# A change to a kernel

A Trainium2 kernel in raw Bass. Each change is traced through the code before it is run; then its result is given, and at the end why.

## The inputs

From the reference program:

~~~python
kernel_name = 'mk_vit_tower_cls_d2_tok_img1024_r4_653138'
~~~

The reference program's inputs, by name, type and shape:

~~~text
x: float32 [32, 3, 96, 96]
cls_tok: float32 [1, 1, 256]
L0_tok_cls_token: float32 [1, 1, 256]
L0_tok_cls_pos_embedding: float32 [1, 1, 256]
L0_tok_ln1_g: float32 [768]
L0_tok_ln1_b: float32 [768]
L0_tok_W: float32 [768, 256]
L0_tok_bias: float32 [256]
L0_tok_ln2_g: float32 [256]
L0_tok_ln2_b: float32 [256]
L0_attn_w_qkv: float32 [384, 256]
L0_attn_w_proj: float32 [256, 256]
L0_attn_q_gain: float32 [16]
L0_ffn_gate_w: float32 [8, 256]
L0_ffn_shared_gate: float32 [512, 256]
L0_ffn_shared_up: float32 [512, 256]
L0_ffn_shared_down: float32 [256, 512]
L0_ffn_r_gate: float32 [8, 512, 256]
L0_ffn_r_up: float32 [8, 512, 256]
L0_ffn_r_down: float32 [8, 256, 512]
L1_attn_wq: float32 [256, 256]
L1_attn_bq: float32 [256]
L1_attn_wk: float32 [256, 256]
L1_attn_bk: float32 [256]
L1_attn_wv: float32 [256, 256]
L1_attn_bv: float32 [256]
L1_attn_wo: float32 [256, 256]
L1_attn_bo: float32 [256]
L1_ffn_qweights: int32 [6, 256, 256]
L1_ffn_scales: float32 [6, 256, 16]
L1_ffn_biases: float32 [6, 256]
L1_ffn_lora_a: float32 [6, 32, 256]
L1_ffn_lora_b: float32 [6, 256, 32]
L1_ffn_ln_gamma: float32 [3, 256]
L1_ffn_ln_beta: float32 [3, 256]
~~~

## The kernel

This version passes the check below. Parts that the changes do not touch are left out, as marked.

~~~python
from contextlib import ExitStack
import numpy as np
import concourse.bass as bass
from concourse import mybir
ALU = mybir.AluOpType
ACT = mybir.ActivationFunctionType
AX = mybir.AxisListType
F32 = mybir.dt.float32
BF16 = mybir.dt.bfloat16
I32 = mybir.dt.int32
U32 = mybir.dt.uint32
P = 128
IMAGES = 32
GRID = 6
PATCHES = GRID * GRID
SEQ = PATCHES + 2
D = 256
KD = D // P
PATCH_DIM = 3 * 16 * 16
KP = PATCH_DIM // P
TOKENS = SEQ * IMAGES
NT = (TOKENS + P - 1) // P
PATCH_TILES = PATCHES * IMAGES // P
PADDED = NT * P
POS_TILE = P // IMAGES
HEADS, KV_HEADS, HD = 16, 4, 16
# ... lines 27 to 32 left out
EXPERTS = 8
EXPERT_COLS = 2 * KD * F + KF * D
SLOT_TILES = (PADDED - EXPERTS) // P + EXPERTS
FFN_BLOCKS = 3
LORA = 32
ROUND = 1.5 * 2.0 ** 23
LN_EPS = 1e-5
F32_EPS = float(np.finfo(np.float32).eps)
def constants():
# ... lines 42 to 56 left out
    ident = np.eye(P)
    upper = (np.arange(P)[:, None] < np.arange(P)[None]).astype(np.float32)
    ones = np.ones((P, P))
    half = np.arange(P) // KEYPAD
    den = np.concatenate([np.repeat((half == i)[:, None], HD, 1) for i in range(2)], 1)
    left8 = np.tile(EXPERTS - np.arange(EXPERTS), (P, 1))
    below = np.tile((np.arange(EXPERTS)[None, :] < np.arange(EXPERTS)[:, None]).reshape(1, -1), (P, 1))
# ... lines 64 to 70 stand in the diff
        cols.append(a)
        where[name] = (at, a.shape[1])
        at += a.shape[1]
    c["tables"] = np.concatenate(cols, 1)
    s = seq[::IMAGES][:SEQ]
# ... lines 76 to 83 left out
class Signal:
    CREDIT = 2
    def __init__(self, nc, ctx, name, after=None, count=0):
        self.sem = after.sem if after else ctx.enter_context(nc.semaphore(name))
        self.start = after.start + count if after else self.CREDIT
    def done(self, tile):
        return tile + 1 + self.start
    def free(self, tile, depth=2):
        return tile + 1 + self.start - depth
class Transfers:
    def __init__(self, nc, ctx, name):
        self.sem = ctx.enter_context(nc.semaphore(name))
    def done(self, n):
        return 16 * n + 32
class Load:
    def __init__(self, nc, ctx, name, transfers):
        self.sem, self.all = ctx.enter_context(nc.semaphore("loaded_" + name)), 16 * transfers
class Steps:
    def __init__(self, nc, ctx, name):
        self.sem = ctx.enter_context(nc.semaphore(name))
        self.base, self.k, self.total, self.looping = 0, 0, 0, False
    def loop(self, first, steps):
        self.total += self.k
        self.first, self.steps, self.k, self.looping = first, steps, 0, True
    def turn(self, j):
        if self.looping:
            self.base, self.k = self.total + (j - self.first) * self.steps, 0
    def close(self, turns):
        assert self.k == self.steps, (self.k, self.steps)
        self.total += turns * self.steps
        self.base, self.k, self.looping = self.total, 0, False
    def one(self):
        self.k += 1
        return 1
    def sofar(self):
        return self.base + self.k
def tower(nc, ins, out):
    ctx = ExitStack()
    with ctx:
        def sb(name, shape, dt=F32):
            return ctx.enter_context(nc.sbuf_tensor(name, shape, dt))
# ... lines 125 to 134 stand in the diff
            transfers.append(s)
            return s
        def signal(name, after=None, count=0):
            s = Signal(nc, ctx, name, after, count)
            if after is None:
                signals.append(s)
            return s
        def view(region, at, *shape):
            n = int(np.prod(shape))
            letters = "abcd"[:len(shape)]
            ap = region[:, at:at + n]
            if len(shape) == 1:
                return ap
            return ap.rearrange(f"p ({' '.join(letters)}) -> p {' '.join(letters)}", **dict(zip(letters, shape)))
        psum = ctx.enter_context(nc.psum_tensor("psum", [P, 8, 512], F32))
        tab = sb("tab", [P, TABLES["tables"].shape[1]])
        def table(name):
            a, n = WHERE[name]
            return tab[:, a:a + n]
        rot = table("rot").rearrange("p (t c d) -> p t c d", t=NT, c=2)
        ident, upper, ones = table("ident"), table("upper"), table("ones")
        den_ones, left8 = table("den"), table("left8")
# ... lines 157 to 162 stand in the diff
        ownb = sb("ownb", [P, 8 * IMAGES], BF16)
        identb = sb("identb", [P, P], BF16)
        h = sb("h", [P, NT, D])
        hst = sb("hst", [P, NT, 2])
        rstd = sb("rstd", [P, NT])
        var_eps = sb("var_eps", [P, NT])
        minus_half = sb("minus_half", [P, 32])
        bn6 = sb("bn6", [P, 2, 2, 6])
        hst6 = sb("hst6", [P, NT, 6])
        gate = sb("gate", [P, 1])
        zeros = sb("zeros", [P, D])
        front = sb("front", [P, PATCH_TILES * PATCH_DIM + PATCH_TILES * D + KP * D])
# ... lines 175 to 183 left out
        ring = sb("ring", [P, 5632])
# ... lines 185 to 188 left out
        moved = view(front, 0, NT, D)
# ... lines 190 to 340 left out
        rstd_ready = [signal(f"rstd_ready{i}") for i in range(5)]
        def rows_ready(dve, step, n):
            dve.wait_ge(step.sem, step.sofar())
            nc.vector.memset(gate[:, :], 0.0)
            for t in range(NT):
                nc.vector.bn_aggr(hst[:, t, :], hst6[:, t, :]).then_inc(step.sem, step.one())
            dve.wait_ge(step.sem, step.sofar())
            nc.vector.tensor_scalar(var_eps[:, :], hst[:, :, 1], LN_EPS, None, ALU.add).then_inc(hst_ready[n].sem, 1)
        def rows_rstd(pool, n):
            pool.wait_ge(hst_ready[n].sem, hst_ready[n].done(0))
            nc.gpsimd.tensor_tensor(rstd[:, :], var_eps[:, :], minus_half[:, 0:NT], ALU.pow).then_inc(rstd_ready[n].sem, 1)
# ... lines 352 to 411 left out
            def turn(j, us):
                n = len(us)
                pool.wait_ge(tok_stats.sem, tok_stats.done(j))
                nc.gpsimd.tensor_tensor(tok_rstd[:, 0:n], tok_var[:, 0:n], minus_half[:, 0:n], ALU.pow).then_inc(tok_rstd_ready.sem, 1)
                pool.wait_ge(tok_stats2.sem, tok_stats2.done(j))
                nc.gpsimd.tensor_tensor(tok_rstd2[:, 0:n], tok_var2[:, 0:n], minus_half[:, 0:n], ALU.pow).then_inc(tok_rstd2_ready.sem, 1)
# ... lines 418 to 443 left out
            def turn(j, us):
                for u in us:
                    t = 2 * j + u
                    act.wait_ge(tok_turned.sem, tok_turned.done(t))
                    act.wait_ge(tok_projected.sem, tok_projected.free(t))
                    nc.scalar.copy(tok_xT[u][:, 0:4, :], psum[:, 2 * u, :])
                    nc.scalar.copy(tok_xT[u][:, 4:KP, :], psum[:, 2 * u + 1, 0:2 * P]).then_inc(tok_xT_ready.sem, 1)
# ... lines 451 to 532 left out
    minus_half[:, 0:1].rearrange("p (a o) -> p a o", o=1).to_broadcast((P, 2, HK)), ALU.pow).then_inc(qkv_rs_ready.sem, 1)
# ... lines 534 to 765 left out
        MOE_CHUNKS = [(a, min(2 * P, TOKENS - a)) for a in range(0, TOKENS, 2 * P)]
        MOE_EARLY = 3
        SHARED_EARLY = 2 * MOE_EARLY
        GROUPS = 2 * len(MOE_CHUNKS) + SLOT_TILES
# ... lines 770 to 794 left out
        moe_normed, moe_turned, moe_xT_ready = Count("moe_normed"), Count("moe_turned"), Count("moe_xT_ready")
        moe_logits, moe_top_ready, moe_tanh = Count("moe_logits"), Count("moe_top_ready"), Count("moe_tanh")
        moe_score_ready, moe_scaled = Count("moe_score_ready"), Count("moe_scaled")
        upto_ready, ranked, slots_ready = Count("upto_ready"), Count("ranked"), Count("slots_ready")
        experts_of_ready = Count("experts_of_ready")
        gate_done, up_done, silu_done, hidden_done = Count("gate_done"), Count("up_done"), Count("silu_done"), Count("hidden_done")
        sh_down, sh_added = Count("sh_down"), Count("sh_added")
        sl_turned, sl_xT_ready = Count("sl_turned"), Count("sl_xT_ready")
        sl_hidden_turned, sl_hT_ready = Count("sl_hidden_turned"), Count("sl_hT_ready")
        sl_down, sl_y_ready = Count("sl_down"), Count("sl_y_ready")
        rows_moved = sem("rows_moved")
        rows_back = [sem(f"rows_back{c}") for c in range(NT // 2)]
# ... lines 807 to 822 left out
        def moe_vector(dve, step):
# ... lines 824 to 904 left out
            for g in range(GROUPS + 1):
# ... lines 906 to 909 left out
                if g >= 1 and slot_step(g - 1) is not None:
                    t = slot_step(g - 1)
                    dve.wait_ge(sl_down.sem, sl_down.done(t))
                    if t >= 2:
                        dve.wait_ge(slot_out[t % 2], 16 * (t // 2))
                    nc.vector.tensor_copy(sl_y[t % 2], psum[:, 2, 0:D]).then_inc(sl_y_ready.sem, 1)
                if g >= 1 and shared_step(g - 1) is not None and shared_step(g - 1)[1] == 1:
# ... lines 917 to 930 stand in the diff
            pool.wait_ge(zeroed.sem, zeroed.all)
            for t in range(NT):
                pool.wait_ge(moe_scaled.sem, moe_scaled.done(t))
                nc.gpsimd.indirect_dma_start(xs_dram, bass.IndirectOffsetOnAxis(ap=slot_of[:, t:t + 1], axis=0),
                                             moved[:, t, :], None).then_inc(rows_moved, 16)
            pool.wait_ge(rows_moved, 16 * NT)
            pool.wait_ge(slot_out[0], 16 * ((SLOT_TILES + 1) // 2))
# ... lines 938 to 954 left out
            sp.dma_start(l1_bias[:, :], ins["l1_bias"]).then_inc(l_l1.sem, 16)
# ... lines 956 to 960 left out
            sp.dma_start(ffn_q, ins["ffn_q"]).then_inc(l_ffn.sem, 16)
            sp.dma_start(ffn_s, ins["ffn_s"]).then_inc(l_ffn.sem, 16)
# ... lines 963 to 1126 left out
        l1_wT = front[:, 8192:9216].bitcast(BF16).rearrange("p (k d) -> p k d", k=KD)
        l1_bias = sb("l1_bias", [P, 6])
# ... lines 1129 to 1133 left out
        ffn_q = view(experts, 0, 3072).bitcast(I32)
        ffn_s = view(experts, 3072, 3072)
        ffn_w = view(experts, 3072, 2 * FFN_BLOCKS, KD, D)
        l1_x = view(experts, 6144, NT, D)
        l1_f = view(experts, 8704, 6, PADDED)
        l1_s = view(experts, 16384, NT, HEADS * IMAGES)
        l1_xT = experts[:, 21504:22784].bitcast(BF16).rearrange("p (k n) -> p k n", k=KD)
        l1_o = view(front, 3840, NT, D)
        small = sb("small", [P, 48])
        w_amax = sb("w_amax", [P, 8])
        w_s = sb("w_s", [P, 8])
        w_inv = sb("w_inv", [P, 8])
        b_s = sb("b_s", [P, 6])
        b_inv = sb("b_inv", [P, 6])
        b_off = sb("b_off", [P, 6])
        peak_in = sb("peak_in", [P, 3])
        peak_row = sb("peak_row", [P, 1])
        peak_diag = sb("peak_diag", [P, 3])
        peaks = sb("peaks", [P, 3])
        tile_peak = sb("tile_peak", [P, NT])
# ... lines 1154 to 1157 left out
        l1_w_ready = signal("l1_w_ready")
        peak_cand = signal("peak_cand")
# ... lines 1160 to 1166 stand in the diff
            nc.vector.tensor_reduce(peak_row[0:n, :], psum[0:n, 7, 0:P], AX.X, ALU.max).then_inc(step.sem, step.one())
            dve.wait_ge(step.sem, step.sofar())
            nc.vector.tensor_scalar(peak_diag[0:n, 0:n], ident[0:n, 0:n], peak_row[0:n, 0:1], None, ALU.mult).then_inc(peak_diag_ready.sem, 1)
            dve.wait_ge(peak_spread.sem, peak_spread.done(i))
            nc.vector.tensor_copy(peaks[:, 0:n], psum[:, 7, 0:n]).then_inc(step.sem, step.one())
            dve.wait_ge(step.sem, step.sofar())
        def peak_tensor(pe, which, n):
            i = BINS[which]
            pe.wait_ge(peak_cand.sem, peak_cand.done(i))
            nc.tensor.transpose(psum[0:n, 7, 0:P], peak_in[:, 0:n], ident).then_inc(peak_turned.sem, 1)
            pe.wait_ge(peak_diag_ready.sem, peak_diag_ready.done(i))
            nc.tensor.matmul(psum[:, 7, 0:n], ones[0:n, :], peak_diag[0:n, 0:n], start=True, stop=True).then_inc(peak_spread.sem, 1)
# ... lines 1179 to 1205 left out
        def l1_weights_tensor(pe, t):
# ... lines 1207 to 1210 left out
            if i == 0:
                pe.wait_ge(sh_added.sem, sh_added.done(MOE_EARLY - 1))
            else:
                pe.wait_ge(l1_w_ready.sem, l1_w_ready.done(i - 1))
            bank = psum[:, 3, :].bitcast(BF16)
            for k in range(KD):
# ... lines 1217 to 1357 stand in the diff
        sm_v = [sm(1, u) for u in range(2)]
        sm_r = [sm(2, u) for u in range(2)]
# ... lines 1360 to 1372 left out
        sm_whole = signal("sm_whole")
        sm_power = signal("sm_power")
# ... lines 1375 to 1381 stand in the diff
        def by_head(ap):
            return ap.rearrange("p (g n) -> p g n", g=HEADS)
# ... lines 1384 to 1390 stand in the diff
            nc.vector.memset(pow_b[:, :], 127.0 * 2.0 ** 23).then_inc(step.sem, step.one())
            nc.vector.reciprocal(small[:, 24:25], peaks[:, 0:1]).then_inc(step.sem, step.one())
            nc.vector.tensor_tensor(small[:, 25:26], small[:, 9:10], small[:, 10:11], ALU.mult).then_inc(step.sem, step.one())
            dve.wait_ge(step.sem, step.sofar())
            nc.vector.tensor_scalar(kq, small[:, 24:25], 127.0, None, ALU.mult).then_inc(step.sem, step.one())
            nc.vector.scalar_tensor_tensor(aw_s, peaks[:, 0:1], HD ** -0.5 / 127.0, small[:, 25:26], ALU.mult, ALU.mult).then_inc(step.sem, step.one())
# ... lines 1397 to 1483 left out
        def l1_softmax_scalar(act):
            act.wait_ge(sm_scale_ready.sem, sm_scale_ready.done(0))
            with act.Fori(0, NT // 2) as j:
# ... lines 1487 to 1496 left out
                for u in range(2):
                    act.wait_ge(sm_poly.sem, sm_poly.done(2 * j + u))
                    nc.scalar.activation(sm_z[u], sm_z[u], ACT.Relu, bias=cq_i).then_inc(sm_relu.sem, 1)
        pv_f = [view(ring, u * N1, N1) for u in range(2)]
        pv_b = [view(ring, 1024 + u * N1 // 2, N1 // 2).bitcast(BF16) for u in range(2)]
        pv_t = [view(ring, 1536 + u * N1 // 2, N1 // 2).bitcast(BF16) for u in range(2)]
        pv_v = [view(ring, 2048 + u * P, P).bitcast(BF16).rearrange("p (c n) -> p c n", c=KD) for u in range(2)]
# ... lines 1504 to 1514 stand in the diff
            nc.vector.reciprocal(small[:, 44:45], peaks[:, 0:1]).then_inc(step.sem, step.one())
            nc.vector.scalar_tensor_tensor(ps_vs, peaks[:, 0:1], 1.0 / (128.0 * 127.0), small[:, 11:12], ALU.mult, ALU.mult).then_inc(step.sem, step.one())
            dve.wait_ge(step.sem, step.sofar())
            nc.vector.tensor_scalar(k_inv, small[:, 44:45], 127.0, None, ALU.mult).then_inc(pv_scale_ready.sem, 1)
            step.loop(0, 2)
            with dve.Fori(0, NT // 2) as j:
                step.turn(j)
# ... lines 1522 to 1559 left out
            peak_tensor(pe, "probs", 1)
# ... lines 1561 to 1649 left out
        def l1_out_tensor(pe):
# ... lines 1651 to 1654 left out
            with pe.Fori(0, NT // 2) as j:
                for u in range(2):
# ... lines 1657 to 1659 left out
                    for k in range(KD):
                        tr = nc.tensor.transpose(psum[:, 4 + u, :].bitcast(BF16)[:, k * P:(k + 1) * P], o_b[u][:, k * P:(k + 1) * P], identb[:, :])
# ... lines 1662 to 1669 left out
        B = FFN_BLOCKS
# ... lines 1671 to 1674 left out
        ffn_xT = view(experts, 16384, KD, PADDED)
# ... lines 1676 to 1680 left out
        ffn_mean = sb("ffn_mean", [P, B])
# ... lines 1682 to 1696 stand in the diff
            a, n = FFN_CHUNKS[c]
# ... lines 1698 to 1704 stand in the diff
                    if n >= 2:
                        pe.wait_ge(lora_stored.sem, lora_stored.done(n - 2))
                    nc.tensor.matmul(psum[:, 5 + n % 2, 0:D], lora_a[0:LORA, i, k * P:(k + 1) * P], lora_b[0:LORA, i, :], start=True, stop=False)
                    nc.tensor.matmul(psum[:, 5 + n % 2, 0:D], ident, ffn_w[:, i, k, :], start=False, stop=True).then_inc(lora_added.sem, 1)
            pe.wait_ge(l_ffn_cols.sem, l_ffn_cols.all)
            pe.wait_ge(lora_stored.sem, lora_stored.done(2 * B * KD - 1))
            for c in range(KD):
                tr = nc.tensor.transpose(psum[:, 5, c * 4 * B:(c + 1) * 4 * B], ffn_in[:, c * P:(c + 1) * P], ident[0:4 * B, 0:4 * B])
            tr.then_inc(ffn_cols_turned.sem, 1)
            pe.wait_ge(ffn_cols_ready.sem, ffn_cols_ready.done(0))
            nc.tensor.matmul(psum[:, 6, 0:4 * B * KD], ones, ffn_cols[:, :, :], start=True, stop=True).then_inc(ffn_cols_summed.sem, 1)
        def lora_scalar(act):
            for i in range(2 * B):
                for k in range(KD):
                    n = KD * i + k
                    act.wait_ge(lora_added.sem, lora_added.done(n))
                    total = lora_sum[:, i // 2, k:k + 1] if i % 2 == 0 else None
# ... lines 1722 to 1724 left out
            act.wait_ge(lora_stored.sem, lora_stored.done(2 * B * KD - 1))
            nc.scalar.mul(lora_mean[:, :, :], lora_sum[:, :, :], -1.0 / D).then_inc(lora_meaned.sem, 1)
            act.wait_ge(lora_meaned.sem, lora_meaned.done(0))
            for b in range(B):
                for k in range(KD):
                    nc.scalar.activation(ffn_w[:, 2 * b, k, :], ffn_w[:, 2 * b, k, :], ACT.Identity, bias=lora_mean[:, b, k:k + 1]).then_inc(ffn_w_ready.sem, 1)
# ... lines 1731 to 1739 stand in the diff
            nc.vector.tensor_reduce(ffn_mean[:, :], sums, AX.X, ALU.add).then_inc(step.sem, step.one())
            dve.wait_ge(step.sem, step.sofar())
            nc.vector.scalar_tensor_tensor(ffn_first_b[:, :, :], ffn_mean[:, :].rearrange("p (b o) -> p b o", o=1).to_broadcast((P, B, KD)),
                                           -1.0 / D, ffn_cols[:, 0:2 * B:2, :], ALU.mult, ALU.add).then_inc(ffn_bias_ready.sem, 1)
        def ffn_vector(dve, step):
            dve.wait_ge(rstd_ready[3].sem, rstd_ready[3].done(0))
# ... lines 1746 to 1820 left out
            def summed(n):
                pe.wait_ge(ffn_squared.sem, ffn_squared.done(n))
                if n >= 2:
                    pe.wait_ge(ffn_var_ready.sem, ffn_var_ready.done(n - 2))
                for u in range(2):
                    for k in range(KD):
                        mm = nc.tensor.matmul(psum[:, 2 + n % 2, u:u + 1], ffn_sq[n % 2][:, k, u * P:(u + 1) * P], ones[:, 0:1],
                                              start=(k == 0), stop=(k == KD - 1))
                mm.then_inc(ffn_summed.sem, 1)
# ... lines 1830 to 1931 left out
        def _(pool):
            setup_pool(pool)
            tok_pool(pool)
            qkv_pool(pool)
# ... lines 1936 to 1942 stand in the diff
        @block.scalar
        def _(act):
            tok_scalar(act)
            qkv_scalar(act)
# ... lines 1947 to 1955 stand in the diff
            ffn_scalar(act)
        @block.tensor
        def _(pe):
            setup_tensor(pe)
            tok_tensor(pe)
            qkv_tensor(pe)
# ... lines 1962 to 1970 stand in the diff
        @block.vector
        def _(dve):
            step = Steps(nc, ctx, "vector_steps")
            setup_vector(dve, step)
            tok_vector(dve, step)
            qkv_vector(dve, step)
# ... lines 1977 to 1982 stand in the diff
            l1_softmax_vector(dve, step)
# ... lines 1984 to 2033 left out
~~~

## The check

Each version is built for the chip and then run in the instruction-level simulator with its race detector on. The run must end, and the outputs must be finite and agree with the reference within bounds. A version can fail by a data race, a semaphore race, a deadlock, NaN or inf, wrong values, a read of memory that it has not written, or a refusal by the build. The simulator fills memory that was never written with NaN and refuses most reads of bytes that still belong to an earlier tile.

## Change 1, to the kernel above

~~~diff
--- before.py
+++ after.py
@@ -64,7 +64,8 @@
     slots = np.tile(np.arange(SLOT_TILES), (P, 1))
     parts = [("rot", rot), ("ident", ident), ("upper", upper), ("ones", ones), ("den", den), ("left8", left8),
              ("below", below), ("slots", slots),
-             ("kv_own", np.arange(P)[:, None] // 32 == np.arange(KV_HEADS)[None])]
+             ("kv_own", np.arange(P)[:, None] // 32 == np.arange(KV_HEADS)[None]),
+             ("odd_even", np.arange(P)[:, None] // HD % 2 == np.arange(2)[None])]
     at, cols, where = 0, [], {}
     for name, a in parts:
         a = a.astype(np.float32)
@@ -125,10 +126,11 @@
         def sem(name):
             return ctx.enter_context(nc.semaphore(name))
         class Count:
-            def __init__(self, name):
-                self.sem = ctx.enter_context(nc.semaphore(name))
+            def __init__(self, name, after=None, total=0):
+                self.sem = after.sem if after else ctx.enter_context(nc.semaphore(name))
+                self.start = after.start + total if after else 0
             def done(self, n):
-                return n + 1
+                return self.start + n + 1
         signals, transfers = [], []
         def transfer(name):
             s = Transfers(nc, ctx, name)
@@ -157,6 +159,7 @@
         below = table("below").rearrange("p (e f) -> p e f", e=EXPERTS)
         slot_ids = table("slots")
         kv_own = table("kv_own")
+        odd_even = table("odd_even")
         maskf = sb("maskf", [P, 4 * SEQ])
         maskb = sb("maskb", [P, 4 * SEQ], BF16)
         ownf = sb("ownf", [P, 8 * IMAGES])
@@ -917,14 +920,6 @@
                     shared_added(shared_step(g - 1)[0])
                 if g < GROUPS and slot_step(g) is not None:
                     l1_weights_vector(dve, step, slot_step(g))
-            for c in range(NT // 2):
-                dve.wait_ge(rows_back[c], 32)
-                dve.wait_ge(sh_added.sem, sh_added.done(c))
-                nc.vector.tensor_tensor(h[:, 2 * c:2 * c + 2, :], h[:, 2 * c:2 * c + 2, :], moved[:, 2 * c:2 * c + 2, :], ALU.add).then_inc(step.sem, step.one())
-                dve.wait_ge(step.sem, step.sofar())
-                for u in range(2):
-                    nc.vector.bn_stats(hst6[:, 2 * c + u, :], h[:, 2 * c + u, :]).then_inc(step.sem, step.one())
-            rows_ready(dve, step, 2)
         def moe_pool(pool):
             rows_rstd(pool, 1)
             pool.wait_ge(slots_ready.sem, slots_ready.done(0))
@@ -1160,7 +1155,7 @@
         peak_turned = signal("peak_turned")
         peak_diag_ready = signal("peak_diag_ready")
         peak_spread = signal("peak_spread")
-        BINS = {"x": 0, "qkv": 1, "scores": 2, "probs": 3, "out": 4}
+        BINS = {"x": 0, "qk": 1, "scores": 2, "probs": 3, "out": 4}
         def peak(dve, step, which, n):
             i = BINS[which]
             dve.wait_ge(peak_turned.sem, peak_turned.done(i))
@@ -1217,141 +1212,186 @@
                 for c in range(2):
                     tr = nc.tensor.transpose(bank[:, k * D + c * P:k * D + c * P + P], l1_wi[i][:, c, k * P:(k + 1) * P], identb[:, :])
             tr.then_inc(l1_w_turned.sem, 1)
-        l1_xb = [view(ring, u * P, P).bitcast(BF16) for u in range(2)]
-        l1_x_ready = signal("l1_x_ready")
-        l1_x_turned = signal("l1_x_turned")
-        l1_xT_ready = signal("l1_xT_ready")
-        l1_projected = signal("l1_projected")
-        l1_f_ready = signal("l1_f_ready")
-        b_off_ready = signal("b_off_ready")
-        CHUNKS = [(0, 512), (512, 512), (1024, 256)]
+        XBANK = [0, 1, 2, 6, 4]
+        l1_xq = [view(ring, u * 2 * D, KD, 2 * P) for u in range(2)]
+        l1_qb = front[:, 0:1280].bitcast(BF16).rearrange("p (c n) -> p c n", c=KD)
+        l1_kb = front[:, 1280:3840].bitcast(BF16).rearrange("p (c h n) -> p c h n", c=KD, h=2)
+        x_cand = sb("x_cand", [P, NT // 2])
+        f_cand = sb("f_cand", [P, 3, 6])
+        neg_mr = sb("neg_mr", [P, NT])
+        round_b = sb("round_b", [P, 1])
+        row_var, row_rstd, row_ready = Count("row_var"), Count("row_rstd"), Count("row_ready")
+        l1_x_done, l1_x_turned = Count("l1_x_done"), Count("l1_x_turned")
+        x_inv_ready, b_off_ready = Count("x_inv_ready"), Count("b_off_ready")
+        l1_xq_ready, l1_xT_ready = Count("l1_xq_ready"), Count("l1_xT_ready")
+        l1_projected, l1_f_ready = Count("l1_projected"), Count("l1_f_ready")
+        qk_inv_ready, qk_biased, qk_ready = Count("qk_inv_ready"), Count("qk_biased"), Count("qk_ready")
+        l1_scored, l1_s_ready, l1_s_peaked = Count("l1_scored"), Count("l1_s_ready"), Count("l1_s_peaked")
+        CHUNKS = [(0, 512), (512, 512), (1024, TOKENS - 1024)]
+        PIECES = [(m, a, n) for a, n in CHUNKS for m in range(4)] + [(m, a, n) for a, n in CHUNKS for m in (4, 5)]
+        PIECE_BANKS = [5, 3, 0, 1, 2, 6, 4]
+        HALVES = [(0, 640), (640, TOKENS - 640)]
         x_s, q_s, aw_s, x0, bq_i, cq_i = (small[:, i:i + 1] for i in range(6))
+        def l1_rows_vector(dve, step):
+            nc.vector.memset(round_b[:, :], ROUND)
+            def summed(c):
+                dve.wait_ge(rows_back[c], 32)
+                dve.wait_ge(sh_added.sem, sh_added.done(c))
+                nc.vector.tensor_tensor(h[:, 2 * c:2 * c + 2, :], h[:, 2 * c:2 * c + 2, :], moved[:, 2 * c:2 * c + 2, :], ALU.add).then_inc(step.sem, step.one())
+                dve.wait_ge(step.sem, step.sofar())
+                for t in (2 * c, 2 * c + 1):
+                    nc.vector.bn_stats(hst6[:, t, :], h[:, t, :]).then_inc(step.sem, step.one())
+                dve.wait_ge(step.sem, step.sofar())
+                nc.vector.memset(gate[:, :], 0.0)
+                for t in (2 * c, 2 * c + 1):
+                    nc.vector.bn_aggr(hst[:, t, :], hst6[:, t, :]).then_inc(step.sem, step.one())
+                dve.wait_ge(step.sem, step.sofar())
+                nc.vector.tensor_scalar(var_eps[:, 2 * c:2 * c + 2], hst[:, 2 * c:2 * c + 2, 1], LN_EPS, None, ALU.add).then_inc(row_var.sem, 1)
+            def centred(c):
+                dve.wait_ge(row_rstd.sem, row_rstd.done(c))
+                nc.vector.scalar_tensor_tensor(neg_mr[:, 2 * c:2 * c + 2], hst[:, 2 * c:2 * c + 2, 0], -1.0, rstd[:, 2 * c:2 * c + 2],
+                                               ALU.mult, ALU.mult).then_inc(row_ready.sem, 1)
+            def peaked(c):
+                dve.wait_ge(l1_x_done.sem, l1_x_done.done(2 * c + 1))
+                nc.vector.tensor_reduce(x_cand[:, c:c + 1], l1_x[:, 2 * c:2 * c + 2, :], AX.XY, ALU.max, apply_absolute_value=True).then_inc(step.sem, step.one())
+            for c in range(NT // 2):
+                summed(c)
+                if c >= 2:
+                    centred(c - 2)
+                if c >= 3:
+                    peaked(c - 3)
+            centred(3)
+            peaked(2)
+            centred(4)
+            peaked(3)
+            peaked(4)
+            nc.vector.memset(l1_qb[:, :, TOKENS:PADDED], 0.0)
+            nc.vector.memset(l1_kb[:, :, :, TOKENS:PADDED], 0.0)
+            dve.wait_ge(step.sem, step.sofar())
+            nc.vector.tensor_reduce(peak_in[:, 0:1], x_cand[:, :], AX.X, ALU.max).then_inc(peak_cand.sem, 1)
+            peak(dve, step, "x", 1)
+        def l1_rows_pool(pool):
+            for c in range(NT // 2):
+                pool.wait_ge(row_var.sem, row_var.done(c))
+                nc.gpsimd.tensor_tensor(rstd[:, 2 * c:2 * c + 2], var_eps[:, 2 * c:2 * c + 2], minus_half[:, 0:2], ALU.pow).then_inc(row_rstd.sem, 1)
+        def l1_rows_scalar(act):
+            for c in range(NT // 2):
+                act.wait_ge(row_ready.sem, row_ready.done(c))
+                for t in (2 * c, 2 * c + 1):
+                    nc.scalar.activation(l1_x[:, t, :], h[:, t, :], ACT.Identity, bias=neg_mr[:, t:t + 1], scale=rstd[:, t:t + 1]).then_inc(l1_x_done.sem, 1)
+        def l1_rows_tensor(pe):
+            for c in range(NT // 2):
+                pe.wait_ge(l1_x_done.sem, l1_x_done.done(2 * c + 1))
+                for u in range(2):
+                    for k in range(KD):
+                        tr = nc.tensor.transpose(psum[:, XBANK[c], k * 2 * P + u * P:k * 2 * P + (u + 1) * P], l1_x[:, 2 * c + u, k * P:(k + 1) * P], ident)
+                tr.then_inc(l1_x_turned.sem, 1)
+            peak_tensor(pe, "x", 1)
         def l1_project_vector(dve, step):
-            dve.wait_ge(rstd_ready[2].sem, rstd_ready[2].done(0))
+            nc.vector.tensor_scalar(x_s, peaks[:, 0:1], 1.0 / 127.0, None, ALU.mult).then_inc(step.sem, step.one())
+            dve.wait_ge(step.sem, step.sofar())
+            nc.vector.reciprocal(small[:, 8:9], x_s).then_inc(x_inv_ready.sem, 1)
+            nc.vector.tensor_scalar(b_s[:, :], w_s[:, 0:6], x_s, None, ALU.mult).then_inc(step.sem, step.one())
+            dve.wait_ge(step.sem, step.sofar())
+            nc.vector.reciprocal(b_inv[:, :], b_s[:, :]).then_inc(step.sem, step.one())
+            dve.wait_ge(step.sem, step.sofar())
+            nc.vector.tensor_tensor(b_off[:, :], l1_bias[:, :], b_inv[:, :], ALU.mult).then_inc(step.sem, step.one())
+            dve.wait_ge(step.sem, step.sofar())
+            nc.vector.tensor_scalar(b_off[:, :], b_off[:, :], ROUND, ROUND, ALU.add, ALU.subtract).then_inc(step.sem, step.one())
+            dve.wait_ge(step.sem, step.sofar())
+            nc.vector.tensor_tensor(b_off[:, :], b_off[:, :], b_s[:, :], ALU.mult).then_inc(b_off_ready.sem, 1)
+            for c in range(NT // 2):
+                dve.wait_ge(l1_xq_ready.sem, l1_xq_ready.done(c))
+                nc.vector.tensor_scalar(l1_xT[:, :, c * 2 * P:(c + 1) * 2 * P], l1_xq[c % 2], ROUND, None, ALU.subtract).then_inc(l1_xT_ready.sem, 1)
+            def peaked(i):
+                m, a, n = PIECES[i]
+                dve.wait_ge(l1_f_ready.sem, l1_f_ready.done(i))
+                j = 2 * (a // 512) + m % 2
+                nc.vector.tensor_reduce(f_cand[:, m // 2, j:j + 1], l1_f[:, m, a:a + n], AX.X, ALU.max, apply_absolute_value=True).then_inc(step.sem, step.one())
+            for i in range(12):
+                peaked(i)
+            dve.wait_ge(step.sem, step.sofar())
+            nc.vector.tensor_reduce(peak_in[:, 0:2], f_cand[:, 0:2, :], AX.X, ALU.max).then_inc(peak_cand.sem, 1)
+            peak(dve, step, "qk", 2)
+            nc.vector.tensor_scalar(small[:, 9:11], peaks[:, 0:2], 1.0 / 127.0, None, ALU.mult).then_inc(step.sem, step.one())
+            dve.wait_ge(step.sem, step.sofar())
+            nc.vector.reciprocal(small[:, 12:14], small[:, 9:11]).then_inc(qk_inv_ready.sem, 1)
+            for i, (a, n) in enumerate(HALVES):
+                dve.wait_ge(qk_biased.sem, qk_biased.done(2 * i + 1))
+                for m in range(2):
+                    nc.vector.tensor_scalar(l1_kb[:, :, m, a:a + n], l1_f[:, 2:4, a:a + n], ROUND, odd_even[:, m:m + 1], ALU.subtract, ALU.mult)
+                nc.vector.tensor_scalar(l1_qb[:, :, a:a + n], l1_f[:, 0:2, a:a + n], ROUND, None, ALU.subtract).then_inc(qk_ready.sem, 1)
+            for i in range(12, 18):
+                peaked(i)
+            dve.wait_ge(step.sem, step.sofar())
+            nc.vector.tensor_reduce(peak_in[:, 1:2], f_cand[:, 2:3, :], AX.XY, ALU.max).then_inc(step.sem, step.one())
+        def l1_project_scalar(act):
+            act.wait_ge(x_inv_ready.sem, x_inv_ready.done(0))
+            for c in range(NT // 2):
+                act.wait_ge(l1_x_turned.sem, l1_x_turned.done(c))
+                if c >= 2:
+                    act.wait_ge(l1_xT_ready.sem, l1_xT_ready.done(c - 2))
+                nc.scalar.activation(l1_xq[c % 2], psum[:, XBANK[c], :].rearrange("p (k n) -> p k n", k=KD), ACT.Identity,
+                                     bias=round_b[:, :], scale=small[:, 8:9]).then_inc(l1_xq_ready.sem, 1)
+            act.wait_ge(b_off_ready.sem, b_off_ready.done(0))
+            for i, (m, a, n) in enumerate(PIECES):
+                act.wait_ge(l1_projected.sem, l1_projected.done(i))
+                nc.scalar.activation(l1_f[:, m, a:a + n], psum[:, PIECE_BANKS[i % 7], 0:n], ACT.Identity,
+                                     bias=b_off[:, m:m + 1], scale=b_s[:, m:m + 1]).then_inc(l1_f_ready.sem, 1)
+            act.wait_ge(qk_inv_ready.sem, qk_inv_ready.done(0))
+            for a, n in HALVES:
+                for m in (1, 0):
+                    nc.scalar.activation(l1_f[:, 2 * m:2 * m + 2, a:a + n], l1_f[:, 2 * m:2 * m + 2, a:a + n], ACT.Identity,
+                                         bias=round_b[:, :], scale=small[:, 12 + m:13 + m]).then_inc(qk_biased.sem, 1)
+        def l1_project_tensor(pe):
+            pe.wait_ge(l1_w_ready.sem, l1_w_ready.done(3))
+            pe.wait_ge(l1_xq_ready.sem, l1_xq_ready.done(NT // 2 - 1))
+            for i, (m, a, n) in enumerate(PIECES):
+                pe.wait_ge(l1_xT_ready.sem, l1_xT_ready.done(min((a + 511) // (2 * P), NT // 2 - 1)))
+                if i >= 7:
+                    pe.wait_ge(l1_f_ready.sem, l1_f_ready.done(i - 7))
+                for k in range(KD):
+                    mm = nc.tensor.matmul(psum[:, PIECE_BANKS[i % 7], 0:n], l1_wT[:, k, m * P:(m + 1) * P], l1_xT[:, k, a:a + n], start=(k == 0), stop=(k == KD - 1))
+                mm.then_inc(l1_projected.sem, 1)
+            peak_tensor(pe, "qk", 2)
+        def score_banks(t):
+            return psum[:, 4 * (t % 2):4 * (t % 2) + 4, 0:P]
+        def l1_score_vector(dve, step):
             for t in range(NT):
-                nc.vector.tensor_scalar(l1_x[:, t, :], h[:, t, :], hst[:, t, 0:1], rstd[:, t:t + 1], ALU.subtract, ALU.mult).then_inc(step.sem, step.one())
-            dve.wait_ge(step.sem, step.sofar())
-            nc.vector.tensor_reduce(peak_in[:, 0:1], l1_x, AX.XY, ALU.max, apply_absolute_value=True).then_inc(peak_cand.sem, 1)
-            peak(dve, step, "x", 1)
-            nc.vector.tensor_scalar(x_s, peaks[:, 0:1], 1.0 / 127.0, None, ALU.mult).then_inc(step.sem, step.one())
-            dve.wait_ge(step.sem, step.sofar())
-            nc.vector.reciprocal(small[:, 8:9], x_s).then_inc(step.sem, step.one())
-            nc.vector.tensor_scalar(b_s[:, :], w_s[:, 0:6], x_s, None, ALU.mult).then_inc(step.sem, step.one())
-            dve.wait_ge(step.sem, step.sofar())
-            nc.vector.tensor_scalar(l1_x, l1_x, small[:, 8:9], ROUND, ALU.mult, ALU.add).then_inc(step.sem, step.one())
-            nc.vector.reciprocal(b_inv[:, :], b_s[:, :]).then_inc(step.sem, step.one())
-            dve.wait_ge(step.sem, step.sofar())
-            nc.vector.tensor_tensor(b_off[:, :], l1_bias[:, :], b_inv[:, :], ALU.mult).then_inc(step.sem, step.one())
-            dve.wait_ge(step.sem, step.sofar())
-            nc.vector.tensor_scalar(b_off[:, :], b_off[:, :], ROUND, ROUND, ALU.add, ALU.subtract).then_inc(step.sem, step.one())
-            dve.wait_ge(step.sem, step.sofar())
-            nc.vector.tensor_tensor(b_off[:, :], b_off[:, :], b_s[:, :], ALU.mult).then_inc(b_off_ready.sem, 1)
-            with dve.Fori(0, NT // 2) as j:
-                for u in range(2):
-                    t = 2 * j + u
-                    dve.wait_ge(l1_x_turned.sem, l1_x_turned.free(t))
-                    nc.vector.tensor_scalar(l1_xb[u], l1_x[:, t, :], ROUND, None, ALU.subtract).then_inc(l1_x_ready.sem, 1)
-            dve.wait_ge(l1_f_ready.sem, l1_f_ready.done(17))
-            for c in range(3):
-                r = nc.vector.tensor_reduce(peak_in[:, c:c + 1], l1_f[:, 2 * c:2 * c + 2, 0:TOKENS], AX.XY, ALU.max, apply_absolute_value=True)
-            r.then_inc(peak_cand.sem, 1)
-            peak(dve, step, "qkv", 3)
-            nc.vector.tensor_scalar(small[:, 9:12], peaks[:, 0:3], 1.0 / 127.0, None, ALU.mult).then_inc(step.sem, step.one())
-            dve.wait_ge(step.sem, step.sofar())
-            nc.vector.reciprocal(small[:, 12:15], small[:, 9:12]).then_inc(step.sem, step.one())
-            dve.wait_ge(step.sem, step.sofar())
-            for c in range(3):
-                nc.vector.tensor_scalar(l1_f[:, 2 * c:2 * c + 2, :], l1_f[:, 2 * c:2 * c + 2, :], small[:, 12 + c:13 + c], ROUND, ALU.mult, ALU.add).then_inc(step.sem, step.one())
-            dve.wait_ge(step.sem, step.sofar())
-            nc.vector.memset(l1_f[:, :, TOKENS:PADDED], ROUND).then_inc(step.sem, step.one())
-            dve.wait_ge(step.sem, step.sofar())
-        def l1_project_tensor(pe):
-            peak_tensor(pe, "x", 1)
-            pe.wait_ge(l1_w_ready.sem, l1_w_ready.done(3))
-            with pe.Fori(0, NT // 2) as j:
-                for u in range(2):
-                    t = 2 * j + u
-                    pe.wait_ge(l1_x_ready.sem, l1_x_ready.done(t))
-                    pe.wait_ge(l1_xT_ready.sem, l1_xT_ready.free(t))
-                    for k in range(KD):
-                        tr = nc.tensor.transpose(psum[:, 4 + u, :].bitcast(BF16)[:, k * P:(k + 1) * P], l1_xb[u][:, k * P:(k + 1) * P], identb[:, :])
-                    tr.then_inc(l1_x_turned.sem, 1)
-            pe.wait_ge(l1_xT_ready.sem, l1_xT_ready.done(NT - 1))
-            i = 0
-            for m in range(6):
-                for a, n in CHUNKS:
-                    if i >= 4:
-                        pe.wait_ge(l1_f_ready.sem, l1_f_ready.done(i - 4))
-                    for k in range(KD):
-                        mm = nc.tensor.matmul(psum[:, i % 4, 0:n], l1_wT[:, k, m * P:(m + 1) * P], l1_xT[:, k, a:a + n], start=(k == 0), stop=(k == KD - 1))
-                    mm.then_inc(l1_projected.sem, 1)
-                    i += 1
-            peak_tensor(pe, "qkv", 3)
-        def l1_project_scalar(act):
-            with act.Fori(0, NT // 2) as j:
-                for u in range(2):
-                    t = 2 * j + u
-                    act.wait_ge(l1_x_turned.sem, l1_x_turned.done(t))
-                    nc.scalar.copy(l1_xT[:, :, bass.ds(t * P, P)],
-                                   psum[:, 4 + u, :].bitcast(BF16)[:, 0:D].rearrange("p (k c) -> p k c", k=KD)).then_inc(l1_xT_ready.sem, 1)
-            act.wait_ge(b_off_ready.sem, b_off_ready.done(0))
-            i = 0
-            for m in range(6):
-                for a, n in CHUNKS:
-                    act.wait_ge(l1_projected.sem, l1_projected.done(i))
-                    nc.scalar.activation(l1_f[:, m, a:a + n], psum[:, i % 4, 0:n], ACT.Identity,
-                                         bias=b_off[:, m:m + 1], scale=b_s[:, m:m + 1]).then_inc(l1_f_ready.sem, 1)
-                    i += 1
-        l1_q = [view(ring, u * P, P).bitcast(BF16).rearrange("p (c n) -> p c n", c=KD) for u in range(2)]
-        l1_kt = [view(ring, 256 + u * P, P).bitcast(BF16).rearrange("p (c n) -> p c n", c=KD) for u in range(2)]
-        l1_kb = [view(ring, 512 + u * 1024, 1024).bitcast(BF16).rearrange("p (c s g n) -> p c s g n", c=KD, s=POS_TILE, g=8) for u in range(2)]
-        l1_staged = signal("l1_staged")
-        l1_scored = signal("l1_scored", after=l1_projected, count=18)
-        l1_s_ready = signal("l1_s_ready")
-        def l1_score_vector(dve, step):
-            step.loop(0, 2)
-            with dve.Fori(0, NT // 2) as j:
-                step.turn(j)
-                for u in range(2):
-                    t = 2 * j + u
-                    dve.wait_ge(l1_scored.sem, l1_scored.free(t))
-                    dve.wait_ge(l1_staged.sem, l1_staged.free(t))
-                    nc.vector.tensor_scalar(l1_q[u], l1_f[:, 0:2, bass.ds(t * P, P)], ROUND, None, ALU.subtract)
-                    nc.vector.tensor_scalar(l1_kt[u], l1_f[:, 2:4, bass.ds(t * P, P)], ROUND, None, ALU.subtract).then_inc(step.sem, step.one())
-                    dve.wait_ge(step.sem, step.sofar())
-                    for c in range(KD):
-                        w = nc.vector.tensor_tensor(
-                            l1_kb[u][:, c],
-                            l1_kt[u][:, c, :].rearrange("p (s o n) -> p s o n", s=POS_TILE, o=1).to_broadcast((P, POS_TILE, 8, IMAGES)),
-                            ownb[:, :].rearrange("p (o g n) -> p o g n", o=1, g=8).to_broadcast((P, POS_TILE, 8, IMAGES)), ALU.mult)
-                    w.then_inc(l1_staged.sem, 1)
-                for u in range(2):
-                    t = 2 * j + u
-                    dve.wait_ge(l1_s_ready.sem, l1_s_ready.done(t))
-                    nc.vector.tensor_reduce(tile_peak[:, bass.ds(t, 1)], l1_s[:, t, :], AX.X, ALU.max, apply_absolute_value=True)
-            step.close(NT // 2)
-            nc.vector.memset(gate[:, :], 0.0).then_inc(step.sem, step.one())
+                dve.wait_ge(l1_scored.sem, l1_scored.done(t))
+                nc.vector.tensor_reduce(tile_peak[:, t:t + 1], score_banks(t), AX.XY, ALU.max, apply_absolute_value=True).then_inc(l1_s_peaked.sem, 1)
+            dve.wait_ge(l1_s_peaked.sem, l1_s_peaked.done(NT - 1))
             dve.wait_ge(step.sem, step.sofar())
             nc.vector.tensor_reduce(peak_in[:, 0:1], tile_peak[:, :], AX.X, ALU.max).then_inc(peak_cand.sem, 1)
-            peak(dve, step, "scores", 1)
+            peak(dve, step, "scores", 2)
+            nc.vector.tensor_scalar(small[:, 11:12], peaks[:, 1:2], 1.0 / 127.0, None, ALU.mult).then_inc(step.sem, step.one())
+            dve.wait_ge(step.sem, step.sofar())
+            nc.vector.reciprocal(small[:, 14:15], small[:, 11:12]).then_inc(step.sem, step.one())
+            dve.wait_ge(step.sem, step.sofar())
+            nc.vector.tensor_scalar(l1_f[:, 4:6, 0:TOKENS], l1_f[:, 4:6, 0:TOKENS], small[:, 14:15], ROUND, ALU.mult, ALU.add).then_inc(step.sem, step.one())
+            nc.vector.memset(l1_f[:, 4:6, TOKENS:PADDED], ROUND).then_inc(step.sem, step.one())
+            dve.wait_ge(step.sem, step.sofar())
         def l1_score_tensor(pe):
-            with pe.Fori(0, NT // 2) as j:
-                for u in range(2):
-                    t = 2 * j + u
-                    pe.wait_ge(l1_staged.sem, l1_staged.done(t))
-                    pe.wait_ge(l1_s_ready.sem, l1_s_ready.free(t))
+            pe.wait_ge(l1_f_ready.sem, l1_f_ready.done(17))
+            for t in range(NT):
+                pe.wait_ge(qk_ready.sem, qk_ready.done(t // 5))
+                if t >= 2:
+                    pe.wait_ge(l1_s_ready.sem, l1_s_ready.done(t - 2))
+                    pe.wait_ge(l1_s_peaked.sem, l1_s_peaked.done(t - 2))
+                for c in range(KD):
                     for s in range(POS_TILE):
-                        for c in range(KD):
-                            mm = nc.tensor.matmul(psum[32 * s:32 * s + 32, u, c * 256:(c + 1) * 256],
-                                                  l1_q[u][:, c, 32 * s:32 * s + 32], l1_kb[u][:, c, s], start=True, stop=True)
-                    mm.then_inc(l1_scored.sem, 1)
-            peak_tensor(pe, "scores", 1)
+                        a = t * P + 32 * s
+                        for r in range(4):
+                            rows_r = slice(32 * r, 32 * r + 32)
+                            mm = nc.tensor.matmul(psum[32 * s:32 * s + 32, 4 * (t % 2) + r, c * 64:(c + 1) * 64],
+                                                  l1_qb[rows_r, c, a:a + 32], l1_kb[rows_r, c, :, a:a + 32], start=True, stop=True)
+                mm.then_inc(l1_scored.sem, 1)
+            peak_tensor(pe, "scores", 2)
         def l1_score_scalar(act):
-            with act.Fori(0, NT // 2) as j:
-                for u in range(2):
-                    t = 2 * j + u
-                    act.wait_ge(l1_scored.sem, l1_scored.done(t))
-                    nc.scalar.copy(l1_s[:, t, :], psum[:, u, :]).then_inc(l1_s_ready.sem, 1)
+            for t in range(NT):
+                act.wait_ge(l1_scored.sem, l1_scored.done(t))
+                nc.scalar.copy(l1_s[:, t, :].rearrange("p (c r x) -> p r c x", c=KD, r=4),
+                               score_banks(t).rearrange("p r (c x) -> p r c x", c=KD)).then_inc(l1_s_ready.sem, 1)
         N1 = HEADS * IMAGES
         sm = lambda i, u: view(ring, (2 * i + u) * N1, N1)
         sm_a = [sm(0, u) for u in range(2)]
@@ -1375,7 +1415,6 @@
         sm_done = signal("sm_done")
         sm_scale_ready = signal("sm_scale_ready")
         kq, x0_inv, x0_add, x30, x0_neg, k_e, rs_aw = (small[:, i:i + 1] for i in range(16, 23))
-        round_b = sb("round_b", [P, 1])
         pow_b = sb("pow_b", [P, 1])
         C0 = 0.35815147
         consts3 = sb("consts3", [P, 3])
@@ -1384,7 +1423,6 @@
         def over_keys(ap):
             return ap.rearrange("p (g o) -> p g o", o=1).to_broadcast((P, HEADS, IMAGES))
         def l1_softmax_vector(dve, step):
-            nc.vector.memset(round_b[:, :], ROUND)
             nc.vector.memset(consts3[:, 0:1], -0.6931)
             nc.vector.memset(consts3[:, 1:2], 0.96963238 / C0)
             nc.vector.memset(consts3[:, 2:3], 1.0 / C0)
@@ -1504,11 +1542,11 @@
         pv_vt = [view(ring, 2304 + u * P, P).bitcast(BF16) for u in range(2)]
         pv_scale_ready = signal("pv_scale_ready")
         pv_quant = signal("pv_quant", after=sm_quant, count=NT)
-        pv_v_staged = signal("pv_v_staged", after=l1_x_ready, count=NT)
-        pv_v_turned = signal("pv_v_turned", after=l1_x_turned, count=NT)
-        pv_v_ready = signal("pv_v_ready", after=l1_xT_ready, count=NT)
+        pv_v_staged = signal("pv_v_staged")
+        pv_v_turned = signal("pv_v_turned")
+        pv_v_ready = signal("pv_v_ready")
         pv_p_ready = signal("pv_p_ready")
-        pv_multiplied = signal("pv_multiplied", after=l1_scored, count=NT)
+        pv_multiplied = signal("pv_multiplied")
         pv_o_ready = signal("pv_o_ready")
         k_inv, ps_vs, a_s, a_inv = (small[:, i:i + 1] for i in (40, 41, 42, 43))
         def l1_pv_vector(dve, step):
@@ -1682,15 +1720,18 @@
         ffn_first_b = sb("ffn_first_b", [P, B, KD])
         lora_sum = sb("lora_sum", [P, B, KD])
         lora_mean = sb("lora_mean", [P, B, KD])
-        ffn_dequant, ffn_scaled = Count("ffn_dequant"), Count("ffn_scaled")
-        lora_added, lora_stored, lora_meaned = Count("lora_added"), Count("lora_stored"), Count("lora_meaned")
-        ffn_w_ready = Count("ffn_w_ready")
-        ffn_cols_turned, ffn_cols_ready = Count("ffn_cols_turned"), Count("ffn_cols_ready")
-        ffn_cols_summed, ffn_bias_ready = Count("ffn_cols_summed"), Count("ffn_bias_ready")
-        ffn_entered, ffn_turned, ffn_xT_ready = Count("ffn_entered"), Count("ffn_turned"), Count("ffn_xT_ready")
-        ffn_first, ffn_squared, ffn_summed = Count("ffn_first"), Count("ffn_squared"), Count("ffn_summed")
-        ffn_var_ready, ffn_rs_ready, ffn_spread = Count("ffn_var_ready"), Count("ffn_rs_ready"), Count("ffn_spread")
-        ffn_normed, ffn_gelu, ffn_second, ffn_added = Count("ffn_normed"), Count("ffn_gelu"), Count("ffn_second"), Count("ffn_added")
+        ffn_dequant, ffn_scaled = Count("ffn_dequant", moe_normed, NT), Count("ffn_scaled", moe_turned, NT)
+        lora_added, lora_stored = Count("lora_added", moe_xT_ready, NT), Count("lora_stored", moe_scaled, NT)
+        lora_meaned, ffn_w_ready = Count("lora_meaned", moe_tanh, 1), Count("ffn_w_ready", moe_logits, NT)
+        ffn_cols_turned, ffn_cols_ready = Count("ffn_cols_turned", moe_top_ready, 1), Count("ffn_cols_ready", moe_score_ready, 1)
+        ffn_cols_summed, ffn_bias_ready = Count("ffn_cols_summed", ranked, 1), Count("ffn_bias_ready", upto_ready, 1)
+        ffn_entered, ffn_turned = Count("ffn_entered", sl_turned, SLOT_TILES), Count("ffn_turned", sl_xT_ready, SLOT_TILES)
+        ffn_xT_ready = Count("ffn_xT_ready", sl_hidden_turned, SLOT_TILES)
+        ffn_first, ffn_squared = Count("ffn_first", gate_done, GROUPS), Count("ffn_squared", silu_done, GROUPS)
+        ffn_summed, ffn_var_ready = Count("ffn_summed", up_done, GROUPS), Count("ffn_var_ready", hidden_done, GROUPS)
+        ffn_rs_ready, ffn_spread = Count("ffn_rs_ready", sl_hT_ready, SLOT_TILES), Count("ffn_spread", sl_down, SLOT_TILES)
+        ffn_normed, ffn_gelu = Count("ffn_normed", sl_y_ready, SLOT_TILES), Count("ffn_gelu", sh_down, NT // 2)
+        ffn_second, ffn_added = Count("ffn_second", sh_added, NT // 2), Count("ffn_added")
         ffn_rest_ready = Count("ffn_rest_ready")
         out_stored = sem("out_stored")
         def tiles_of_chunk(c):
@@ -1698,7 +1739,7 @@
             return [(a // P + u, min(P, n - u * P)) for u in range(2)]
         def lora_tensor(pe):
             pe.wait_ge(l_lora.sem, l_lora.all)
-            pe.wait_ge(ffn_scaled.sem, ffn_scaled.done(0))
+            pe.wait_ge(ffn_scaled.sem, ffn_scaled.done(2 * B - 1))
             for i in range(2 * B):
                 for k in range(KD):
                     n = KD * i + k
@@ -1731,9 +1772,13 @@
         def lora_pool(pool):
             pool.wait_ge(l_ffn.sem, l_ffn.all)
             ffn_f = view(experts, 0, 3072)
-            nc.gpsimd.tensor_scalar(ffn_f, ffn_q, 1.0 / 7.5, -1.0, ALU.mult, ALU.add).then_inc(ffn_dequant.sem, 1)
-            pool.wait_ge(ffn_dequant.sem, ffn_dequant.done(0))
-            nc.gpsimd.tensor_tensor(ffn_s, ffn_s, ffn_f, ALU.mult).then_inc(ffn_scaled.sem, 1)
+            for i in range(2 * B):
+                w = slice(i * KD * D, (i + 1) * KD * D)
+                nc.gpsimd.tensor_scalar(ffn_f[:, w], ffn_q[:, w], 1.0 / 7.5, -1.0, ALU.mult, ALU.add).then_inc(ffn_dequant.sem, 1)
+            pool.wait_ge(ffn_dequant.sem, ffn_dequant.done(2 * B - 1))
+            for i in range(2 * B):
+                w = slice(i * KD * D, (i + 1) * KD * D)
+                nc.gpsimd.tensor_tensor(ffn_s[:, w], ffn_s[:, w], ffn_f[:, w], ALU.mult).then_inc(ffn_scaled.sem, 1)
         def lora_vector(dve, step):
             dve.wait_ge(ffn_cols_summed.sem, ffn_cols_summed.done(0))
             sums = psum[:, 6, 0:4 * B * KD].rearrange("p (m c) -> p m c", c=KD)[:, 0:2 * B:2, :]
@@ -1936,7 +1981,7 @@
             att_pool(pool)
             out_pool(pool)
             moe_pool(pool)
-            rows_rstd(pool, 2)
+            l1_rows_pool(pool)
             lora_pool(pool)
             l1_softmax_pool(pool)
             ffn_pool(pool)
@@ -1947,9 +1992,10 @@
             att_scalar(act)
             out_scalar(act)
             moe_scalar(act)
-            lora_scalar(act)
+            l1_rows_scalar(act)
             l1_project_scalar(act)
             l1_score_scalar(act)
+            lora_scalar(act)
             l1_softmax_scalar(act)
             l1_pv_scalar(act)
             l1_out_scalar(act)
@@ -1962,9 +2008,10 @@
             att_tensor(pe)
             out_tensor(pe)
             moe_tensor(pe)
-            lora_tensor(pe)
+            l1_rows_tensor(pe)
             l1_project_tensor(pe)
             l1_score_tensor(pe)
+            lora_tensor(pe)
             l1_pv_tensor(pe)
             l1_out_tensor(pe)
             ffn_tensor(pe)
@@ -1977,6 +2024,7 @@
             att_vector(dve, step)
             out_vector(dve, step)
             moe_vector(dve, step)
+            l1_rows_vector(dve, step)
             l1_project_vector(dve, step)
             l1_score_vector(dve, step)
             lora_vector(dve, step)
~~~

### Trace

1. Hunks, in order.
 - `odd_even` joins the tables.
 - `Count` gains `after`/`total`, so it can reuse a semaphore at an offset.
 - The MoE tail (row add, stats) moves to `l1_rows_vector`.
 - `BINS["qkv"]` becomes `"qk"`.
 - The projection is rewritten. It uses `l1_xq` (ring 0:1024), `l1_qb` (front 0:1280), `l1_kb` (front 1280:3840), `XBANK`, `PIECES` over 7 PSUM banks, and peak bank 7.
 - Scoring is rewritten with banks 0-3 for even t and 4-7 for odd t. DVE and ACT both read them.
 - `round_b` moves earlier, and four of the PV signals get fresh semaphores.
 - FFN and LoRA counts reuse MoE semaphores, and `lora_pool` is split into six parts.
 - LoRA moves behind scoring on ACT and PE. `rows_rstd(pool, 2)` becomes `l1_rows_pool`.

2. Sizes: TOKENS = 38*32 = 1216, NT = 10, PADDED = 1280, SLOT_TILES = 1272//128 + 8 = 17. `l1_qb` holds 2*1280 bf16 = 1280 fp32 words. `l1_kb` holds 2*2*1280 bf16 = 2560 words, ending at 3840 where `l1_o` begins. These fit.

3. Row stage. For c = 0, DVE waits on `rows_back[0]` at 32 and on `sh_added`, adds, waits on its step, runs bn_stats and bn_aggr, and increments `row_var`. Pool waits on `row_var.done(0)` = 1 and increments `row_rstd`. `centred(0)` runs at c = 2 and increments `row_ready`. ACT writes tiles 0 and 1 of `l1_x`, taking `l1_x_done` to 2. At c = 4, DVE runs `centred(2)` and `peaked(1)`, then centred 3, peaked 2, centred 4, peaked 3 and peaked 4. ACT at c = 2 needs only `row_ready` = 3, so no cycle forms. `round_b` is memset ahead of every DVE increment that ACT later waits on.

4. Does `l1_qb` overwrite `moved` (front 0:2560) while it is read? The first memset follows `peaked(4)`, which waits on ACT's last row. That row depends on the final add and stats. Every `moved` read is finished, and each `rows_back` was waited on. Other users of front 2560:3840 are in left-out lines.

5. Transposes. PE waits on `l1_x_done.done(2c+1)` and fills banks 0, 1, 2, 6, 4 with 512 fp32 columns each. ACT reads them under `l1_x_turned.done(c)` and writes `l1_xq[c % 2]`; from c = 2 it waits on `l1_xT_ready.done(c-2)`. DVE subtracts ROUND into `l1_xT`. PE waits for `l1_xq_ready.done(4)` before the pieces, so ACT has finished those banks.

6. Pieces. Piece 0 is (0, 0, 512) in bank 5. Piece 7 is in bank 5 again and waits on `l1_f_ready.done(0)`. Piece 17 is (5, 1024, 192), bank index 3, bank 0, and waits on piece 10. The `l1_xT` wait is (0+511)//256 = 1 for a = 0 and (1024+511)//256 = 5, clipped to 4, for a = 1024. Each piece has its columns.

7. Peaks. `j = 2 * (a // 512) + m % 2` gives 0 to 5 with none missed, so `f_cand` is fully written per group. In-place biasing touches only l1_f rows 0-3, after `qk_inv_ready`, which follows DVE's reads of pieces 0-11. DVE's later reads of rows 4-5 are disjoint.

8. Score operands. `HALVES` splits at 640, and `t // 5` switches at t = 5, column 640. t = 9 reads up to 1280, where both buffers are zeroed from 1216. Each matmul has K = 32, M = 32 and N = 2*32 = 64, and writes 64 columns. Head order is c*8 + r*2 + m, matching `"p (c r x) -> p r c x"` with x covering m and 32 keys. Row tile r always writes bank 4*(t%2)+r, so different row tiles do not meet in one bank; this respects the Trainium skill's PSUM page, which says two row tiles must not.

9. Who releases a score bank? PE at t ≥ 2 waits on `l1_s_ready.done(t - 2)` and `l1_s_peaked.done(t - 2)`. At t = 2 both are 1; at t = 5 both are 4; at t = 9 both are 8. So within the loop PE learns that ACT finished copies 0 to 7. Copies 8 (banks 0-3) and 9 (banks 4-7) remain outstanding.

10. What does PE write next? `peak_tensor(pe, "scores", 2)` waits only on `peak_cand.done(2)`, then runs `nc.tensor.transpose(psum[0:n, 7, 0:P], ...)`: partitions 0-1, bank 7, columns 0-127. ACT's last copy reads `score_banks(9)` = `psum[:, 4:8, 0:128]`, which contains exactly those bytes.

11. Does `peak_cand` carry ACT's completion indirectly? DVE increments it after `l1_s_peaked.done(NT - 1)` and its own step. Its t = 9 reduction waits only on `l1_scored.done(9)`. No DVE wait here names `l1_s_ready`; the old DVE loop had `dve.wait_ge(l1_s_ready.sem, l1_s_ready.done(t))`, and it was removed. The old copies also read banks 0 and 1, away from bank 7. PE's last ACT knowledge is copy 7. Copy 9 and the bank 7 transpose are therefore unordered.

12. The next PE work repeats it. `lora_tensor` waits on `l_lora` and on Pool's `ffn_scaled`, then writes bank 5 at n = 0 and bank 6 at n = 1. The `lora_stored` wait begins at n = 2. Banks 5 and 6 are also in copy 9.

13. A related exposure: for every t, DVE's reduction and ACT's copy both start on `l1_scored.done(t)` and read the same four banks on all quadrants. The Trainium skill's PSUM page says ScalarE-read with VectorE-read in one bank × quadrant collides. Whether the detector flags a read pair is not shown; step 11 does not need it.

14. Reused counts. `ffn_scaled` starts at `moe_turned` + 10 and is waited on at 10 + 6 = 16. `ffn_dequant` is 10 + 6 on `moe_normed`. Pool arrives after `l1_rows_pool`, which needs the final MoE rows, so those earlier counts are complete. Some totals (`moe_top_ready`, `ranked`) rest on left-out increments. Engine order for LoRA agrees: after scores on PE, ACT and DVE, so no cycle appears.

15. Weighing: the bank 7 write against ACT's copy of tile 9 lacks ordering on every schedule, though the values may well come out right by timing. The LoRA writes to banks 5 and 6 come later, and concurrent DVE/ACT bank reads add weight. The forecast is a data race in PSUM at the end of scoring.

Verdict before the run: it fails with a data race (chance of passing: 12 in 100).

### Result

The version failed with a data race.

~~~text
PsumBankConflict: PSUM bank conflict (core 0): DVE READ(psum) and the earlier Activation READ(psum) both use PSUM bank 0, partitions 0-31, and nothing orders them: the earlier instruction is Activation instruction #262 and engine DVE is only synchronized with Activation instructions through #261.
Prior Instruction I-1015 : ACT TensorCopy wait:S[l1_scored]>=1 out=[dt.float32@experts_set+16384:[[24576, 128], [64, 4], [256, 2], [1, 64]]] in=[dt.float32@psum_set:[[4096, 128], [512, 4], [1, 128]]]  update:S[l1_s_ready]++1
Current Instruction I-5342 : DVE TensorReduce wait:S[l1_scored]>=1 out=[dt.float32@tile_peak_set:[[10, 128], [1, 1]]] in=[dt.float32@psum_set:[[4096, 128], [512, 4], [1, 128]]] op=AluOpType.max axis=AxisListType.XY apply_absolute_value=True  update:S[l1_s_peaked]++1
~~~

## Trying a fix

Step 13 found it: for t = 0, ACT #262 and DVE's `TensorReduce` both wait only for `l1_scored` >= 1 and read bank 0, partitions 0-31; DVE knows Activation only through #261. Waiting for `l1_s_ready` keeps the PSUM reduction and also closes steps 10-12.

~~~diff
--- before.py
+++ after.py
@@ -1359,5 +1359,5 @@
         def l1_score_vector(dve, step):
             for t in range(NT):
-                dve.wait_ge(l1_scored.sem, l1_scored.done(t))
+                dve.wait_ge(l1_s_ready.sem, l1_s_ready.done(t))
                 nc.vector.tensor_reduce(tile_peak[:, t:t + 1], score_banks(t), AX.XY, ALU.max, apply_absolute_value=True).then_inc(l1_s_peaked.sem, 1)
             dve.wait_ge(l1_s_peaked.sem, l1_s_peaked.done(NT - 1))
~~~

DVE now reads each score tile after ACT's copy, and that copy follows PE's matmuls. PE still waits for both readers before reusing a set. At t = 9 the wait is for 10, so `peak_cand` carries copy 9 and the bank 7, 5 and 6 writes are ordered. ACT waits on nothing from this loop, so no cycle forms. The risk is a second fault later: the reused MoE semaphores rest partly on left-out lines. Chance of passing: 72 in 100.

The patched version passed the check.

The run confirms the one-line patch; it was not run on a chip. It cures the fault and gives up the overlap of DVE's reduction with ACT's copy of the same tile, while the reduction still reads PSUM. The forecast's "ACT waits on nothing from this loop" holds only directly: copy t waits for PE, which from t = 2 waits on `l1_s_peaked.done(t - 2)`. That reaches back two tiles, so no cycle forms. Making ACT wait for DVE instead would leave copy 9 unordered against bank 7.

## Why change 1 failed

The PSUM page of the Trainium skill states the deciding rule: two different engines may not access one bank × quadrant together, and ScalarE-read with VectorE-read is included. Before the change DVE reduced `l1_s` in SBUF, after ACT's copy, and touched no score bank.

A chip would be harmed where the two reads overlap. By that page such reads raise `PSUM_COLLISION` and mostly return wrong data. This kernel was not run on a chip.

The trace in hindsight. The forecast named the right kind of failure, but by another cause. Steps 10 and 11 decided it on PE's bank 7 transpose against ACT's copy of tile 9. The reported pair stands in step 13, as "A related exposure", and in step 15, as added weight.

Step 6 is false in "bank index 3, bank 0": `PIECE_BANKS[3]` is 1, and its wait on piece 10 still fits. Step 15 ranks wrongly with "concurrent DVE/ACT bank reads add weight": that pair is met first, at t = 0, so the reported race is at the start of scoring and not, as step 15 forecasts, "at the end of scoring".

The result settles step 13's doubt, "Whether the detector flags a read pair is not shown". The faults of steps 11 and 12 follow from the code, but no run reports them. The patched version lacks them, since `peak_cand` now follows `l1_s_ready.done(9)`. Steps 4 and 14 rested partly on left-out lines.

To carry over. When a change makes two engines access one PSUM bank × quadrant, check that waits order those accesses, directly or through another engine, even if both only read; a common wait on the TensorE producer orders neither against the other.
